# Quantized gated mixing followed by a top-two low-rank expert layer

A Trainium2 kernel in raw Bass, and a series of changes to it. Each change is traced through the code, then its result is given.

The kernel is one block of five hand-synchronised instruction streams over four batches of 256 rows, with eight PSUM banks `A[0]` to `A[7]`. It first scales and quantizes normalised rows and side rows in `q1`, using smoothing factors that gpsimd spreads into `diag` and the tensor engine broadcasts into PSUM for `smooth`, and repeats this with `q2`. Weights stream through the four-slot `raw` ring: sync loads a chunk, the scalar engine's `split` writes its high part and raises `s_whi`, and gpsimd's `lo` writes its low part and raises `s_wlo`, which lets sync refill the slot. The expert phase gathers routed rows, runs the gate, up and down products per tile, and scatters results to `yg`. Last, sync loads both result rows per token into `yr`, they are weighted by `share` and added to `xs_all`, and sync stores each batch.

## The inputs

The reference program's inputs, by name, type and shape:

~~~text
x: float32 [4, 256, 256]
fside_BxS2xS2_0: float32 [4, 256, 256]
ctx_1024: float32 [4, 256, 128]
g_xattn: float32 [1]
g_ffn: float32 [1]
L0_ffn_expert_wealth: float32 [8]
L0_ffn_conf_W: float32 [8, 256]
L0_ffn_conf_b: float32 [8]
L0_ffn_base_gate: float32 [256, 896]
L0_ffn_base_up: float32 [256, 896]
L0_ffn_base_down: float32 [896, 256]
L0_ffn_gate_A: float32 [8, 256, 64]
L0_ffn_gate_B: float32 [8, 64, 896]
L0_ffn_up_A: float32 [8, 256, 64]
L0_ffn_up_B: float32 [8, 64, 896]
L0_ffn_down_A: float32 [8, 896, 64]
L0_ffn_down_B: float32 [8, 64, 256]
~~~

## The kernel

This version passes the check below. Parts that the changes do not touch are left out, as marked.

~~~python
from contextlib import ExitStack
import concourse.bass as bass
from concourse import mybir
ALU = mybir.AluOpType
ACT = mybir.ActivationFunctionType
F32 = mybir.dt.float32
F32R = mybir.dt.float32r
I32 = mybir.dt.int32
U32 = mybir.dt.uint32
BF16 = mybir.dt.bfloat16
AX_X = mybir.AxisListType.X
P = 128
EPS = 1e-6
LN_EPS = 1e-5
QMAX = 127.0
ROUND = 1.5 * 2.0 ** 23
BIG = 3.0e38
GE = 2
def pair_tiles(pairs, groups):
    return (pairs + groups * (P - 1)) // P
def products_of(m):
    def split_product(outs, hi, lo, whi, wlo, first, last):
# ... lines 23 to 31 left out
def build(nc, x, fside, ctxw, g_xattn, g_ffn, wealth, conf_W, conf_b,
          base_gate, base_up, base_down, gate_A, gate_B, up_A, up_B, down_A, down_B, xn, gun, yg, out):
    NB, S, H = x.shape
    I2 = ctxw.shape[2]
    E, _, R = gate_A.shape
    I = base_gate.shape[1]
    ER = E * R
    SCALING = 16.0 / 64.0
    TB = S // P
    NT = NB * TB
    HC, EC, IC = H // P, ER // P, I // P
    IH = I // 2
    K = 2
    NG = K * NT
    PAIRS = NG * P
    G = E // GE
    GR = GE * R
    PT = pair_tiles(PAIRS, G)
# ... lines 50 to 53 left out
    with stack:
        def sem(name):
            return stack.enter_context(nc.semaphore(name))
        def sb(name, shape, dt=F32, scope=stack):
            return scope.enter_context(nc.sbuf_tensor(name, shape, dt))
        def ps(name, shape, dt=F32, scope=stack):
            return scope.enter_context(nc.psum_tensor(name, shape, dt))
# ... lines 61 to 71 left out
        RING, RW = 4, 512
# ... lines 73 to 84 left out
            def s1(name, shape, dt=F32):
                return sb(name, shape, dt, part1)
# ... lines 87 to 168 left out
            def s2(name, shape, dt=F32):
                return sb(name, shape, dt, part2)
# ... lines 171 to 191 left out
        with part3:
            yr = sb("yr", [P, K, NT, H], F32, part3)
        psum = ExitStack()
        with psum:
            A = [ps(f"bank{i}", [P, 512], F32, psum) for i in range(8)]
# ... lines 197 to 216 left out
        s_ratio, s_sq, s_srs = sem("s_ratio"), sem("s_sq"), sem("s_srs")
        s_diag, s_bc, s_smooth, s_am1, s_inv1 = sem("s_diag"), sem("s_bc"), sem("s_smooth"), sem("s_am1"), sem("s_inv1")
        s_scaled, s_clip, s_q1i, s_q1Tp, s_q1T = sem("s_scaled"), sem("s_clip"), sem("s_q1i"), sem("s_q1Tp"), sem("s_q1T")
        s_diagw, s_wbc, s_wrow, s_mm1, s_deq1 = sem("s_diagw"), sem("s_wbc"), sem("s_wrow"), sem("s_mm1"), sem("s_deq1")
# ... lines 221 to 236 left out
        d_xin, d_y = sem("d_xin"), sem("d_y")
        d_bin = [sem("d_bin0"), sem("d_bin1")]
        s_gadd, s_uadd = sem("s_gadd"), sem("s_uadd")
        s_direct = sem("s_direct")
        s_xT, s_xhi, s_xlo = sem("s_xT"), sem("s_xhi"), sem("s_xlo")
        s_A, s_xac, s_xaT, s_xahi, s_xalo = sem("s_A"), sem("s_xac"), sem("s_xaT"), sem("s_xahi"), sem("s_xalo")
        s_g, s_u, s_silu, s_h = sem("s_g"), sem("s_u"), sem("s_silu"), sem("s_h")
        s_hT, s_hhi, s_hlo = sem("s_hT"), sem("s_hhi"), sem("s_hlo")
        s_Wd = sem("s_Wd")
        s_down, s_zc, s_zT, s_zhi, s_zlo, s_y, s_yc = (sem("s_downp"), sem("s_zc"), sem("s_zT"), sem("s_zhi"), sem("s_zlo"),
                                                       sem("s_y"), sem("s_yc"))
        d_rows = [sem(f"d_rows{b}") for b in range(NB)]
        s_out1, s_outr, d_out = sem("s_out1"), sem("s_outr"), sem("d_out")
        chunks = []
        def view(n):
            return raw[:, n % RING, :]
        def add(moves, hi, lo, width):
            chunks.append((moves, hi, lo, width))
        def add_rows(source, hi, lo):
            for i in range(2):
                cols = slice(i * IH, (i + 1) * IH)
                add([(view(len(chunks))[:, 0:IH], source[:, cols])], hi[:, cols], lo[:, cols], IH)
        for gu, w in enumerate((base_gate, base_up)):
            for c in range(HC):
                add_rows(w[c * P:(c + 1) * P, :], Wbase_hi[:, gu, c, :], Wbase_lo[:, gu, c, :])
        CH_BASE = len(chunks)
        for c in range(HC):
            for gu, w in enumerate((gate_A, up_A)):
                add([(view(len(chunks)).rearrange("p (e r) -> p e r", e=E), w[:, c * P:(c + 1) * P, :].rearrange("e h r -> h e r"))],
                    WA_hi[:, c, gu].rearrange("p g r -> p (g r)"), WA_lo[:, c, gu].rearrange("p g r -> p (g r)"), ER)
        CH_A = len(chunks)
        for gu, w in enumerate((gate_B, up_B)):
            for g in range(G):
                add_rows(w[GE * g:GE * (g + 1)].rearrange("e r i -> (e r) i"), WB_hi[:, gu, g, :], WB_lo[:, gu, g, :])
        CH_B = len(chunks)
        for c in range(IC):
            add([(view(len(chunks)).rearrange("p (e r) -> p e r", e=E), down_A[:, c * P:(c + 1) * P, :].rearrange("e i r -> i e r"))],
                WdA_hi[:, c].rearrange("p g r -> p (g r)"), WdA_lo[:, c].rearrange("p g r -> p (g r)"), ER)
        CH_DA = len(chunks)
        for g in range(0, G, 2):
            add([(view(len(chunks)).rearrange("p (g h) -> p g h", g=2), down_B[GE * g:GE * (g + 2)].rearrange("(g a) r h -> (a r) g h", a=GE))],
                WdB_hi[:, g:g + 2, :].rearrange("p g h -> p (g h)"), WdB_lo[:, g:g + 2, :].rearrange("p g h -> p (g h)"), 2 * H)
        CH_1 = len(chunks)
        for c0 in range(0, IC, 2):
            c1 = min(c0 + 2, IC)
            w = (c1 - c0) * H
            add([(view(len(chunks))[:, 0:w].rearrange("p (c h) -> p c h", h=H),
                  base_down[c0 * P:c1 * P, :].rearrange("(c p) h -> p c h", p=P))],
                Wd_hi[:, c0:c1, 0:H], Wd_lo[:, c0:c1, 0:H], w)
        NCH = len(chunks)
        landed = []
        for n in range(NCH):
            landed.append((landed[n - RING] if n >= RING else 0) + 16 * len(chunks[n][0]))
        PRE = NT - 2
        def results(b, k):
            g0 = (k * NT + TB * b) * P
            return yg[g0:g0 + TB * P, :].rearrange("(t p) h -> p t h", p=P)
        block = stack.enter_context(nc.Block())
        @block.sync
        def _(sp):
            xv = x.rearrange("b (j p) h -> p (b j) h", p=P)
            for b in range(NB):
                sp.dma_start(xs_all[:, 2 * b:2 * b + 2, :], xv[:, 2 * b:2 * b + 2, :]).then_inc(d_x[b], 16)
            for n, (moves, _, _, _) in enumerate(chunks):
                if n >= RING:
                    sp.wait_ge(s_wlo, n - RING + 1)
                for dst, src in moves:
                    sp.dma_start(dst, src).then_inc(d_raw[n % RING], 16)
            sp.wait_ge(d_y, 16 * PT)
            for b in range(NB):
                for k in range(K):
                    sp.dma_start(yr[:, k, TB * b:TB * (b + 1), :], results(b, k)).then_inc(d_rows[b], 16)
            ov = out.rearrange("b (j p) h -> b p j h", p=P)
            for b in range(NB):
                sp.wait_ge(s_outr, TB * (b + 1))
                sp.dma_start(ov[b], xs_all[:, TB * b:TB * (b + 1), :]).then_inc(d_out, 16)
            sp.wait_ge(d_out, 16 * NB)
        @block.gpsimd
        def _(pool):
            g = nc.gpsimd
            g.memset(ident[:, :], 0.0).then_inc(s_zero, 1)
            g.memset(ones[:, :], 1.0).then_inc(s_ones, 1)
            pool.wait_ge(s_zero, 1)
            g.affine_select(out=ident[:, :], in_=ident[:, :], compare_op=ALU.not_equal, fill=1.0, base=0,
                            pattern=[[-1, P]], channel_multiplier=1).then_inc(s_ident, 1)
            pool.wait_ge(s_ident, 1)
            g.tensor_copy(identb[:, :], ident[:, :]).then_inc(s_identb, 1)
            g.memset(before[:, :], 1.0).then_inc(s_before0, 1)
            pool.wait_ge(s_before0, 1)
            g.affine_select(out=before[:, :], in_=before[:, :], compare_op=ALU.is_ge, fill=0.0, base=-1,
                            pattern=[[1, P]], channel_multiplier=-1).then_inc(s_before, 1)
            pool.wait_ge(s_before, 1)
            g.tensor_copy(beforeb[:, :], before[:, :]).then_inc(s_before, 1)
            g.memset(onesb[:, :], 1.0).then_inc(s_onesb, 1)
            for i, value in enumerate((ROUND, -ROUND)):
                g.memset(rounder[:, i:i + 1], value).then_inc(s_rounder, 1)
            for e in range(E):
# ... lines 334 to 337 left out
            def split_lo(n):
                _, hi, lo, width = chunks[n]
                src = raw[:, n % RING, 0:width]
                if n >= CH_1:
                    src = src.rearrange("p (c h) -> p c h", h=H)
                pool.wait_ge(s_whi, n + 1)
                g.tensor_tensor(lo, src, hi, ALU.subtract).then_inc(s_wlo, 1)
            lo_done = [0]
            def lo(count):
                for _ in range(count):
                    split_lo(lo_done[0])
                    lo_done[0] += 1
            def spread(n, factors):
                return (diag[:, 0:n, :], ident[:, :].unsqueeze(1).to_broadcast([P, n, P]), factors.unsqueeze(2).to_broadcast([P, n, P]),
                        ALU.mult)
            lo(4)
            pool.wait_ge(s_srs, 4)
            for b in range(NB):
                for w in range(2):
                    if b >= 1:
                        pool.wait_ge(s_bc, 2 * b - 1 + w)
                    g.tensor_tensor(diag[:, 2 * w:2 * w + 2, :], ident[:, :].unsqueeze(1).to_broadcast([P, HC, P]),
                                    s_rs[:, w, b, :].unsqueeze(2).to_broadcast([P, HC, P]), ALU.mult).then_inc(s_diag, 1)
            lo(4)
            for b in range(NB):
                pool.wait_ge(s_inv1, b + 1)
                if b == 0:
                    pool.wait_ge(s_bc, 2 * NB)
                else:
                    pool.wait_ge(s_wbc, b)
                g.tensor_tensor(*spread(2, sc1[:, b, 2:4])).then_inc(s_diagw, 1)
                lo(2)
            for b in range(NB):
                pool.wait_ge(s_sg, b + 1)
                g.tensor_tensor(q2[:, b, 0:2, :], hq[:, b % 2, :, 0:I2], hq[:, b % 2, :, I2:2 * I2], ALU.mult).then_inc(s_a, 1)
            pool.wait_ge(s_wbc, NB)
            pool.wait_ge(s_srs2, 1)
            for b in range(NB):
                if b >= 1:
                    pool.wait_ge(s_bc2, b)
                g.tensor_tensor(*spread(2, s_rs2[:, :, b])).then_inc(s_diag2, 1)
            lo(2)
            for b in range(NB):
                pool.wait_ge(s_inv2, b + 1)
                if b == 0:
                    pool.wait_ge(s_bc2, NB)
                else:
                    pool.wait_ge(s_cbc, b)
                g.tensor_tensor(*spread(2, sc2[:, b, 2:4])).then_inc(s_diagc, 1)
                lo(1)
            lo(CH_1 - lo_done[0])
            def gather(j):
                if j:
                    pool.wait_ge(s_xT, j)
                g.indirect_dma_start(out=xin[:, :], out_offset=None, in_=xn,
                                     in_offset=bass.IndirectOffsetOnAxis(ap=tok[:, j:j + 1], axis=0)).then_inc(d_xin, 16)
            def gather_base(j):
                if j >= 3:
                    pool.wait_ge(s_gadd, j - 1)
                    pool.wait_ge(s_uadd, j - 1)
                g.indirect_dma_start(out=bin_[:, j % 2].rearrange("p a i -> p (a i)"), out_offset=None, in_=gun,
                                     in_offset=bass.IndirectOffsetOnAxis(ap=tok[:, j:j + 1], axis=0)).then_inc(d_bin[j % 2], 16)
            def scatter(j):
                pool.wait_ge(s_yc, j + 1)
                g.indirect_dma_start(out=yg, out_offset=bass.IndirectOffsetOnAxis(ap=dest[:, j:j + 1], axis=0),
                                     in_=yb[:, :], in_offset=None).then_inc(d_y, 16)
            pool.wait_ge(s_plan, 1)
            pool.wait_ge(d_xn, 16 * NB)
            pool.wait_ge(s_share, 3)
            gather(0)
            gather(1)
            for i in range(2):
                pool.wait_ge(d_bn[i], 16 * NT // 2)
            pool.wait_ge(s_direct, 1)
            gather_base(1)
            gather_base(2)
            for n in range(CH_1, NCH):
                split_lo(n)
            for j in range(1, PT + 3):
                if 2 <= j < PT:
                    gather(j)
                if 3 <= j < PT:
                    gather_base(j)
                if j >= 3:
                    scatter(j - 3)
        @block.scalar
        def _(act):
            a = nc.scalar
            wv = fside.rearrange("b (j p) h -> p b j h", p=P)
            cv = ctxw.rearrange("b (j p) h -> p b j h", p=P)
            for b in range(NB):
                a.dma_start(q1[:, 2:4, b, :], wv[:, b]).then_inc(d_w[b], 16)
            for b in range(NB):
                a.dma_start(q2[:, b, 2:4, :], cv[:, b]).then_inc(d_c, 16)
            a.dma_start(cW[:, :], conf_W).then_inc(d_small, 16)
            a.dma_start(rows[:, 0, :], conf_b.rearrange("(a e) -> a e", a=1).to_broadcast([P, E])).then_inc(d_small, 16)
            a.dma_start(rows[:, 1, :], wealth.rearrange("(a e) -> a e", a=1).to_broadcast([P, E])).then_inc(d_small, 16)
            a.dma_start(gin[:, 0:1], g_xattn.rearrange("(a e) -> a e", a=1).to_broadcast([P, 1])).then_inc(d_small, 16)
            a.dma_start(gin[:, 1:2], g_ffn.rearrange("(a e) -> a e", a=1).to_broadcast([P, 1])).then_inc(d_small, 16)
            def split(count, end=CH_1):
                for _ in range(count):
                    if done[0] >= end:
                        break
                    n = done[0]
                    _, hi, _, width = chunks[n]
                    src = raw[:, n % RING, 0:width]
                    if n >= CH_1:
                        src = src.rearrange("p (c h) -> p c h", h=H)
                    act.wait_ge(d_raw[n % RING], landed[n])
                    a.copy(hi, src).then_inc(s_whi, 1)
                    done[0] += 1
            done = [0]
            act.wait_ge(s_var, 1)
            a.activation(rstd[:, :], mv[:, :, 1], ACT.Sqrt).then_inc(s_std, 1)
            split(4)
            act.wait_ge(s_ratio, 1)
            a.activation(s_rs[:, 1], tmp8[:, :, :], ACT.Sqrt).then_inc(s_sq, 1)
            split(4)
            def integers(b, clip, read, made, to, frm):
                act.wait_ge(clip, b + 1)
                if b >= 2:
                    act.wait_ge(read, b - 1)
                a.activation(to, frm, ACT.Identity, bias=rounder[:, 1:2]).then_inc(made, 1)
            def row_copy(b, made, used, copied):
                act.wait_ge(made, b + 1)
                if b >= 2:
                    act.wait_ge(used, b - 1)
                a.copy(wrow[:, b % 2, :], A[6 + b % 2][:, 0:S]).then_inc(copied, 1)
            act.wait_ge(s_rounder, 2)
            a.activation(warm[:, :], ones[:, 0:1], ACT.Silu).then_inc(s_warm, 1)
            for step in range(NB + 2):
                if step < NB:
                    for i in range(4):
                        act.wait_ge(s_inv1, step + 1)
                        a.activation(q1[:, i, step, :], q1[:, i, step, :], ACT.Identity, scale=inv1[:, step, i:i + 1],
                                     bias=rounder[:, 0:1]).then_inc(s_scaled, 1)
                b = step - 1
                if 0 <= b < NB:
                    integers(b, s_clip, s_q1Tp, s_q1i, q1i[:, b % 2], q1[:, :, b, :])
                    split(1)
                b = step - 2
                if 0 <= b < NB:
                    row_copy(b, s_wbc, s_deq1, s_wrow)
                    split(1)
            for b in range(NB):
                act.wait_ge(s_deq1, b + 1)
                a.activation(hq[:, b % 2, :, 0:I2], hq[:, b % 2, :, 0:I2], ACT.Silu).then_inc(s_sg, 1)
            act.wait_ge(d_small, 80)
            a.activation(gates[:, :], gin[:, :], ACT.Tanh).then_inc(s_gate, 1)
            split(2)
            act.wait_ge(s_ratio2, 1)
            a.activation(s_rs2[:, 1], tmp4[:, :], ACT.Sqrt).then_inc(s_sq2, 1)
            for step in range(NB + 2):
                if step < NB:
                    for i in range(4):
                        act.wait_ge(s_inv2, step + 1)
                        a.activation(q2[:, step, i, :], q2[:, step, i, :], ACT.Identity, scale=inv2[:, step, i:i + 1],
                                     bias=rounder[:, 0:1]).then_inc(s_scaled2, 1)
                b = step - 1
                if 0 <= b < NB:
                    integers(b, s_clip2, s_q2Tp, s_q2i, q2i[:, b % 2], q2[:, b])
                b = step - 2
                if 0 <= b < NB:
# ... lines 501 to 505 left out
                    if b < 2:
                        split(2)
            def x2_hi(b):
                act.wait_ge(s_x2Tp, b + 1)
                a.dma_start(xn[b * S:(b + 1) * S, :].rearrange("(t p) h -> p t h", p=P), q1[:, 0:2, b, :]).then_inc(d_xn, 16)
                a.copy(x2T_hi[:, b].rearrange("p c s -> p (c s)"), X2[b][:, :]).then_inc(s_x2hi, 1)
            act.wait_ge(s_q2i, NB)
            for b in range(NB):
                act.wait_ge(s_var2, b + 1)
                a.activation(rstd2[:, TB * b:TB * (b + 1)], mv2[:, TB * b:TB * (b + 1), 1], ACT.Sqrt).then_inc(s_std2, 1)
                if b >= 1:
                    x2_hi(b - 1)
                split(2)
            def base_out(t):
                for gu, (made, copied, pp) in enumerate(((s_bg, s_bgc, pG), (s_bu, s_buc, pU))):
                    act.wait_ge(made, t + 1)
                    if t >= 2 and gu == 0:
                        act.wait_ge(d_bn[t % 2], 16 * (t // 2))
                    elif t == 0 and gu == 0:
                        act.wait_ge(s_x1, NB)
                    a.copy(brow[:, t % 2, gu].rearrange("p (a i) -> p a i", a=2), pp[:, :, 0:IH]).then_inc(copied, 1)
# ... lines 527 to 535 left out
            a.activation(bids[:, :, :], bids[:, :, :], ACT.Sigmoid).then_inc(s_sig, 1)
            split(2)
            base_out(1)
            split(2)
            base_out(2)
            act.wait_ge(s_dif, 1)
            a.activation(share[:, 0, :], dif[:, :], ACT.Sigmoid).then_inc(s_share, 1)
            a.activation(share[:, 1, :], dif[:, :], ACT.Sigmoid, scale=-1.0).then_inc(s_share, 1)
            for t in range(3, PRE):
                split(3)
                base_out(t)
            split(CH_1)
# ... lines 548 to 550 left out
            def x_hi(j):
                act.wait_ge(s_xT, j + 1)
                if not (isinstance(j, int) and j == 0):
                    act.wait_ge(s_A, j)
                if isinstance(j, int) and j == 1:
                    act.wait_ge(s_direct, 1)
                a.copy(xT_hi[:, :, :].rearrange("p c q -> p (c q)"), pX[:, 0:H]).then_inc(s_xhi, 1)
            def xa_hi(j, first=False):
                act.wait_ge(s_xaT, j + 1)
                if not first:
                    act.wait_ge(s_u, j)
                a.copy(xaT_hi[:, :, :].rearrange("p a q -> p (a q)"), pX[:, H:H + 2 * P]).then_inc(s_xahi, 1)
            def group(j):
                src = gid[0:1, j:j + 1] if isinstance(j, int) else gid[0:1, bass.ds(j, 1)]
                return act.value_load(src, min_val=0, max_val=G - 1)
            def down_A_group(j, i, g):
                if isinstance(j, int) and j == 0:
                    act.wait_ge(s_wlo, CH_DA)
                else:
                    act.wait_ge(s_down, j)
                to, w = ((Wd_hi, WdA_hi), (Wd_lo, WdA_lo))[i]
                a.copy(to[:, :, H:H + GR], w[:, :, bass.ds(g, 1), :].rearrange("p c a r -> p c (a r)")).then_inc(s_Wd, 1)
            def silu(j):
                act.wait_ge(s_gadd, j + 1)
                a.activation(gb[:, :], gb[:, :], ACT.Silu).then_inc(s_silu, 1)
            def h_hi(j, first=False):
                act.wait_ge(s_hT, j + 1)
                if not first:
                    act.wait_ge(s_down, j)
                a.copy(hT_hi[:, :, :].rearrange("p c q -> p (c q)"),
                       pT[:, :, :].rearrange("p a q -> p (a q)")[:, 0:I]).then_inc(s_hhi, 1)
            def z_hi(j, first=False):
                act.wait_ge(s_zT, j + 1)
                if not first:
                    act.wait_ge(s_y, j)
                a.copy(zT_hi[:, :], pX[:, 0:P]).then_inc(s_zhi, 1)
# ... lines 587 to 605 left out
            for i in range(2):
                act.wait_ge(d_bn[i], 16 * NT // 2)
            split(NCH - CH_1, NCH)
            tile(0, back=False, back2=False)
            tile(1, back2=False)
            tile(2, back3=False)
            with act.Fori(3, PT - 1) as j:
                tile(j)
            tile(PT - 1, last=True)
            g = group(PT - 1)
            h_hi(PT - 1)
            z_hi(PT - 2)
            down_A_group(PT - 1, 0, g)
            down_A_group(PT - 1, 1, g)
            z_hi(PT - 1)
        @block.vector
        def _(dve):
            v = nc.vector
            chains = [0]
            s_chain = sem("s_chain")
            def link(ins):
                ins.then_inc(s_chain, 1)
                chains[0] += 1
                dve.wait_ge(s_chain, chains[0])
            for t in range(NT):
                dve.wait_ge(d_x[t // TB], 16)
                v.bn_stats(bst[:, t, :], xs_all[:, t, :]).then_inc(s_stat, 1)
            for t in range(NT):
                dve.wait_ge(s_stat, t + 1)
                ins = v.bn_aggr(mv[:, t, :], bst[:, t, :])
            link(ins)
            v.tensor_scalar(mv[:, :, 1], mv[:, :, 1], LN_EPS, None, ALU.add).then_inc(s_var, 1)
            for b in range(NB):
                dve.wait_ge(s_wT, b + 1)
# ... lines 640 to 644 left out
            for t in range(NT):
                v.tensor_scalar(q1[:, t % TB, t // TB, :], xs_all[:, t, :], mv[:, t, 0:1], rstd[:, t:t + 1],
                                ALU.subtract, ALU.mult).then_inc(s_xn, 1)
            for b in range(NB):
# ... lines 649 to 656 left out
            dve.wait_ge(s_srs, 2)
            v.tensor_tensor(tmp8[:, :, :], amx[:, 0], tmp8[:, :, :], ALU.mult).then_inc(s_ratio, 1)
            for b in range(NB):
                dve.wait_ge(s_cT, b // 2 + 1)
                v.tensor_reduce(amx2[:, 1, b:b + 1], A[6 + b // 2][:, (b % 2) * S:(b % 2 + 1) * S], AX_X, ALU.max,
                                apply_absolute_value=True).then_inc(s_camax, 1)
            dve.wait_ge(s_sq, 1)
            v.tensor_scalar(s_rs[:, 1], s_rs[:, 1], EPS, None, ALU.max).then_inc(s_srs, 1)
            dve.wait_ge(s_srs, 3)
            v.reciprocal(s_rs[:, 0], s_rs[:, 1]).then_inc(s_srs, 1)
            dve.wait_ge(s_srs, 4)
            def smooth(b):
                dve.wait_ge(s_bc, 2 * b + 2)
                dve.wait_ge(s_xn, NT)
                dve.wait_ge(d_w[b], 16)
                for w in range(2):
                    qv = q1[:, 2 * w:2 * w + 2, b, :]
                    v.tensor_tensor(qv, qv, A[b][:, w * H:(w + 1) * H].unsqueeze(1).to_broadcast([P, 2, H]), ALU.mult).then_inc(s_smooth, 1)
                dve.wait_ge(s_smooth, 2 * b + 2)
                v.tensor_reduce(am1[:, b, :], q1[:, :, b, :], AX_X, ALU.max, apply_absolute_value=True).then_inc(s_am1, 1)
                dve.wait_ge(s_am1, b + 1)
                scales(am1[:, b, :], inv1[:, b, :], sc1[:, b, :], s_inv1, b)
            def scales(am, inv, sc, s_inv, b):
                link(v.tensor_scalar(am, am, EPS, None, ALU.max))
                v.tensor_scalar(sc, am, 1.0 / QMAX, None, ALU.mult)
                link(v.reciprocal(inv, am))
                v.tensor_scalar(inv, inv, QMAX, None, ALU.mult).then_inc(s_inv, 1)
            def clip1(b):
                dve.wait_ge(s_scaled, 4 * b + 4)
                qf = q1[:, :, b, :]
                v.tensor_scalar(qf, qf, ROUND + QMAX, ROUND - QMAX, ALU.min, ALU.max).then_inc(s_clip, 1)
            def q1T_copy(b):
                dve.wait_ge(s_q1Tp, b + 1)
                if b >= 2:
                    dve.wait_ge(s_mm1, b - 1)
                v.tensor_copy(q1T[:, b % 2].rearrange("p a c s -> p (a c s)"), Ab[b % 2][:, :]).then_inc(s_q1T, 1)
# ... lines 693 to 721 left out
            def smooth2(b):
                dve.wait_ge(s_bc2, b + 1)
                dve.wait_ge(d_c, 16 * NB)
                link(v.tensor_tensor(q2[:, b].rearrange("p (w j) q -> p w j q", w=2), q2[:, b].rearrange("p (w j) q -> p w j q", w=2),
                                     A[b][:, 0:2 * I2].rearrange("p (w q) -> p w q", w=2).unsqueeze(2).to_broadcast([P, 2, 2, I2]),
                                     ALU.mult))
                link(v.tensor_reduce(am2[:, b, :], q2[:, b], AX_X, ALU.max, apply_absolute_value=True))
# ... lines 729 to 733 left out
            def clip2(b):
                dve.wait_ge(s_scaled2, 4 * b + 4)
                qf = q2[:, b].rearrange("p i h -> p (i h)")
                v.tensor_scalar(qf, qf, ROUND + QMAX, ROUND - QMAX, ALU.min, ALU.max).then_inc(s_clip2, 1)
            def x1_norm(b):
                dve.wait_ge(s_std2, b + 1)
                rs = rstd2[:, TB * b:TB * (b + 1)]
                link(v.reciprocal(rs, rs))
                for t in range(TB * b, TB * (b + 1)):
                    v.tensor_scalar(q1[:, t % TB, t // TB, :], xs_all[:, t, :], mv2[:, t, 0:1], rstd2[:, t:t + 1],
                                    ALU.subtract, ALU.mult).then_inc(s_x2, 1)
            def x2_lo(b):
                dve.wait_ge(s_x2hi, b + 1)
                v.tensor_tensor(x2T_lo[:, b].rearrange("p c s -> p (c s)"), X2[b][:, :],
                                x2T_hi[:, b].rearrange("p c s -> p (c s)"), ALU.subtract).then_inc(s_x2lo, 1)
            def x1_rows(b):
# ... lines 750 to 757 left out
                xv_ = xs_all[:, 2 * b:2 * b + 2, :]
                v.tensor_tensor(xv_, xv_, hq[:, b % 2], ALU.add).then_inc(s_x1, 1)
                dve.wait_ge(s_x1, b + 1)
                for t in range(TB * b, TB * (b + 1)):
# ... lines 762 to 766 left out
                vs = mv2[:, TB * b:TB * (b + 1), 1]
                v.tensor_scalar(vs, vs, LN_EPS, None, ALU.add).then_inc(s_var2, 1)
            for step in range(NB + 5):
                if step < NB:
# ... lines 771 to 784 left out
            def row(r):
                return rows[:, r, :].unsqueeze(1).to_broadcast([P, NT, E])
            def per_tile(ap):
                return ap.unsqueeze(2).to_broadcast([P, NT, E])
            dve.wait_ge(s_conf, 1)
            dve.wait_ge(d_small, 80)
            v.tensor_tensor(bids[:, :, :], A[4][:, 0:NT * E].rearrange("p (t e) -> p t e", t=NT), row(0), ALU.add).then_inc(s_logit, 1)
            dve.wait_ge(s_sig, 1)
            dve.wait_ge(s_down1, E)
# ... lines 794 to 816 left out
            CNT = NG * G
            def floor_of(out_, in_, plus):
                link(v.tensor_scalar(out_, in_, 1.0 / P, plus - 0.5 + 0.5 / P, ALU.mult, ALU.add))
                link(v.tensor_scalar(out_, out_, ROUND, ROUND, ALU.add, ALU.subtract))
# ... lines 821 to 832 left out
            v.tensor_tensor(atrow[:, :, :], prow[:, :].unsqueeze(2).to_broadcast([P, NG, P]),
                            fcol[:, :].unsqueeze(1).to_broadcast([P, NG, P]), ALU.is_equal).then_inc(s_atrow, 1)
            link(v.tensor_tensor(attile[:, :, :], ptile[:, :].unsqueeze(2).to_broadcast([P, NG, PT]),
                                 fcol[:, 0:PT].unsqueeze(1).to_broadcast([P, NG, PT]), ALU.is_equal))
# ... lines 837 to 857 left out
            dve.wait_ge(s_share, 2)
            v.tensor_scalar(share[:, :, :], share[:, :, :], gates[:, 1:2], None, ALU.mult).then_inc(s_share, 1)
            dve.wait_ge(s_plan, 1)
            dve.wait_ge(s_share, 3)
            dve.wait_ge(d_xn, 16 * NB)
            def x_lo(j):
                dve.wait_ge(s_xhi, j + 1)
                v.tensor_tensor(xT_lo[:, :, :].rearrange("p c q -> p (c q)"), pX[:, 0:H],
                                xT_hi[:, :, :].rearrange("p c q -> p (c q)"), ALU.subtract).then_inc(s_xlo, 1)
            def mask_of(j, a):
                m_ = mask[:, j, :] if isinstance(j, int) else mask[:, bass.ds(j, 1), :].rearrange("p a e -> p (a e)")
                if a == 1:
                    return m_.unsqueeze(2).to_broadcast([P, GE, R])
                return m_.unsqueeze(1).unsqueeze(3).to_broadcast([P, a, GE, R])
            def xa_mask(j, first=False):
                dve.wait_ge(s_A, j + 1)
                if not first:
                    dve.wait_ge(s_xaT, j)
                v.tensor_tensor(xa[:, :, :, :], pX[:, H:2 * H].rearrange("p (a e r) -> p a e r", a=2, e=GE), mask_of(j, 2),
                                ALU.mult).then_inc(s_xac, 1)
            def z_mask(j, first=False):
                dve.wait_ge(s_down, j + 1)
                if not first:
                    dve.wait_ge(s_zT, j)
                v.tensor_tensor(zb[:, :, :], pY[:, H:H + GR].rearrange("p (e r) -> p e r", e=GE), mask_of(j, 1),
                                ALU.mult).then_inc(s_zc, 1)
            def xa_lo(j):
                dve.wait_ge(s_xahi, j + 1)
                v.tensor_tensor(xaT_lo[:, :, :].rearrange("p a q -> p (a q)"), pX[:, H:H + 2 * P],
                                xaT_hi[:, :, :].rearrange("p a q -> p (a q)"), ALU.subtract).then_inc(s_xalo, 1)
            def halves(ap):
                return ap.rearrange("p (a i) -> p a i", a=2)
            def g_add(j, slot, first=False):
                dve.wait_ge(s_g, j + 1)
                if first:
                    v.tensor_copy(halves(gb[:, :]), pG[:, :, 0:IH]).then_inc(s_gadd, 1)
                    return
                dve.wait_ge(d_bin[slot], 8 * j + (0, 8)[slot])
                dve.wait_ge(s_h, j)
                v.tensor_tensor(halves(gb[:, :]), pG[:, :, 0:IH], halves(bin_[:, slot, 0, :]), ALU.add).then_inc(s_gadd, 1)
            def u_add(j, slot, first=False):
                dve.wait_ge(s_u, j + 1)
                if first:
                    v.tensor_copy(halves(hbuf[:, :]), pU[:, :, 0:IH]).then_inc(s_uadd, 1)
                    return
                dve.wait_ge(s_hT, j)
                v.tensor_tensor(halves(hbuf[:, :]), pU[:, :, 0:IH], halves(bin_[:, slot, 1, :]), ALU.add).then_inc(s_uadd, 1)
            def h_mul(j):
                dve.wait_ge(s_silu, j + 1)
                dve.wait_ge(s_uadd, j + 1)
                v.tensor_tensor(hbuf[:, :], hbuf[:, :], gb[:, :], ALU.mult).then_inc(s_h, 1)
            def h_lo(j):
                dve.wait_ge(s_hhi, j + 1)
                v.tensor_tensor(hT_lo[:, :, :].rearrange("p c q -> p (c q)"),
                                pT[:, :, :].rearrange("p a q -> p (a q)")[:, 0:I],
                                hT_hi[:, :, :].rearrange("p c q -> p (c q)"), ALU.subtract).then_inc(s_hlo, 1)
            def z_lo(j):
                dve.wait_ge(s_zhi, j + 1)
                v.tensor_tensor(zT_lo[:, :], pX[:, 0:P], zT_hi[:, :], ALU.subtract).then_inc(s_zlo, 1)
            def y_copy(j, first=False):
                dve.wait_ge(s_y, j + 1)
                if not first:
                    dve.wait_ge(d_y, 16 * j)
                v.tensor_copy(yb[:, :], pY[:, 0:H]).then_inc(s_yc, 1)
# ... lines 922 to 947 left out
            with dve.Fori(4, PT - 2, 2) as j:
                tile(j, 0)
                tile(j + 1, 1)
            tile(PT - 1, (PT - 1) % 2, last=True)
            z_lo(PT - 2)
            h_lo(PT - 1)
            y_copy(PT - 2)
            z_mask(PT - 1)
            z_lo(PT - 1)
            y_copy(PT - 1)
            for b in range(NB):
                dve.wait_ge(d_rows[b], 16 * K)
                for k, done in enumerate((s_out1, s_outr)):
                    for t in range(TB * b, TB * (b + 1)):
                        if k:
                            dve.wait_ge(s_out1, t + 1)
                        v.scalar_tensor_tensor(out=xs_all[:, t, :], in0=yr[:, k, t, :], scalar=share[:, k, t:t + 1],
                                               in1=xs_all[:, t, :], op0=ALU.mult, op1=ALU.add).then_inc(done, 1)
        @block.tensor
        def _(pe):
            m = nc.tensor
            pe.wait_ge(s_ident, 1)
            pe.wait_ge(s_identb, 1)
            pe.wait_ge(s_ones, 1)
            for b in range(NB):
                pe.wait_ge(d_w[b], 16)
                for c in range(HC):
                    for j in range(TB):
                        ins = m.transpose(A[4 + b][:, c * S + j * P:c * S + (j + 1) * P], q1[:, 2 + j, b, c * P:(c + 1) * P], ident[:, :])
                ins.then_inc(s_wT, 1)
# ... lines 978 to 982 left out
                ins.then_inc(s_xT1, 1)
            for b in range(NB):
                pe.wait_ge(d_c, 16 * NB)
                pe.wait_ge(s_wamax, NB)
                for j in range(TB):
                    ins = m.transpose(A[6 + b // 2][:, (b % 2) * S + j * P:(b % 2) * S + (j + 1) * P], q2[:, b, 2 + j, :], ident[:, :])
                if b % 2:
                    ins.then_inc(s_cT, 1)
            pe.wait_ge(s_xamax, NB)
            for b in range(NB):
                for w in range(2):
                    pe.wait_ge(s_diag, 2 * b + w + 1)
                    m.matmul(A[b][:, w * H:(w + 1) * H], ones[:, :], diag[:, 2 * w:2 * w + 2, :].rearrange("p a q -> p (a q)"),
                             start=True, stop=True).then_inc(s_bc, 1)
            pe.wait_ge(s_camax, NB)
            def products1(b):
                pe.wait_ge(s_q1T, b + 1)
                if b >= 2:
                    pe.wait_ge(s_deq1, b - 1)
                for j in range(TB):
                    for c in range(HC):
                        ins = m.matmul(A[4 + b % 2][:, j * S:(j + 1) * S], q1T[:, b % 2, 0, c, j * P:(j + 1) * P],
                                       q1T[:, b % 2, 1, c, :], start=(c == 0), stop=(c == HC - 1))
                ins.then_inc(s_mm1, 1)
            for b in range(NB):
# ... lines 1008 to 1019 left out
                if b >= 2:
                    pe.wait_ge(s_wrow, b - 1)
                m.matmul(A[6 + b % 2][:, 0:S], ones[:, :], diag[:, 0:2, :].rearrange("p a q -> p (a q)"), start=True, stop=True).then_inc(s_wbc, 1)
            products1(NB - 1)
            pe.wait_ge(s_wrow, NB)
# ... lines 1025 to 1030 left out
            for b in range(NB):
                pe.wait_ge(s_diag2, b + 1)
                m.matmul(A[b][:, 0:2 * I2], ones[:, :], diag[:, 0:2, :].rearrange("p a q -> p (a q)"), start=True, stop=True).then_inc(s_bc2, 1)
            def products2(b):
                pe.wait_ge(s_q2T, b + 1)
# ... lines 1036 to 1041 left out
            for b in range(NB):
# ... lines 1043 to 1051 left out
                if b >= 2:
                    pe.wait_ge(s_crow, b - 1)
                m.matmul(A[6 + b % 2][:, 0:S], ones[:, :], diag[:, 0:2, :].rearrange("p a q -> p (a q)"), start=True, stop=True).then_inc(s_cbc, 1)
            products2(NB - 1)
            pe.wait_ge(d_small, 80)
# ... lines 1057 to 1080 left out
            def base_product(gu, c, x_hi, x_lo, last):
                pp = (pG, pU)[gu]
                return split_product([pp[:, i, 0:IH] for i in range(2)], x_hi, x_lo,
                                     [Wbase_hi[:, gu, c, i * IH:(i + 1) * IH] for i in range(2)],
                                     [Wbase_lo[:, gu, c, i * IH:(i + 1) * IH] for i in range(2)], c == 0, last)
# ... lines 1086 to 1101 left out
            for b in range(NB):
                pe.wait_ge(s_x2lo, max(b + 1, 3) if b % 2 else b + 1)
                logits(b)
            pe.wait_ge(s_confTc, NB)
# ... lines 1106 to 1113 left out
            CNT = NG * G
# ... lines 1115 to 1132 left out
            def group(j):
                src = gid[0:1, j:j + 1] if isinstance(j, int) else gid[0:1, bass.ds(j, 1)]
                return pe.value_load(src, min_val=0, max_val=G - 1)
            def x_T(j, first=False):
                pe.wait_ge(d_xin, 16 * (j + 1))
                for c in range(HC):
                    ins = m.transpose(pX[:, c * P:(c + 1) * P], xin[:, c * P:(c + 1) * P], ident[:, :])
                ins.then_inc(s_xT, 1)
            def project_A(j, e, first=False):
                pe.wait_ge(s_xlo, j + 1)
                for c in range(HC):
                    wsl = [w[:, c, :, bass.ds(e, 1), :].rearrange("p a g r -> p a (g r)") for w in (WA_hi, WA_lo)]
                    ins = split_product([pX[:, H:2 * H].rearrange("p (a r) -> p a r", a=2)], xT_hi[:, c, :], xT_lo[:, c, :],
                                        [wsl[0]], [wsl[1]], c == 0, c == HC - 1)
                ins.then_inc(s_A, 1)
            def xa_T(j):
                pe.wait_ge(s_xac, j + 1)
                for gu in range(2):
                    ins = m.transpose(pX[:, H + gu * P:H + (gu + 1) * P], xa[:, gu].rearrange("p e r -> p (e r)"), ident[:, :])
                ins.then_inc(s_xaT, 1)
# ... lines 1153 to 1187 left out
            def z_T(j):
                pe.wait_ge(s_zc, j + 1)
                m.transpose(pX[:, 0:P], zb[:, :, :].rearrange("p e r -> p (e r)"), ident[:, :]).then_inc(s_zT, 1)
            def down_B_products(j, e):
                pe.wait_ge(s_zlo, j + 1)
                wsl = [w[:, bass.ds(e, 1), :].rearrange("p a w -> p (a w)") for w in (WdB_hi, WdB_lo)]
                split_product([pY[:, 0:H]], zT_hi[:, :], zT_lo[:, :], [wsl[0]], [wsl[1]], False, True).then_inc(s_y, 1)
# ... lines 1195 to 1241 left out
_INS = ['x', 'fside_BxS2xS2_0', 'ctx_1024', 'g_xattn', 'g_ffn', 'L0_ffn_expert_wealth', 'L0_ffn_conf_W', 'L0_ffn_conf_b',
        'L0_ffn_base_gate', 'L0_ffn_base_up', 'L0_ffn_base_down', 'L0_ffn_gate_A', 'L0_ffn_gate_B', 'L0_ffn_up_A',
        'L0_ffn_up_B', 'L0_ffn_down_A', 'L0_ffn_down_B']
def kernel(**inputs):
# ... lines 1246 to 1251 left out
    for name in _INS:
        a = _np.ascontiguousarray(inputs[name])
        arrays[f"in_{name}_dram"] = a
        args.append(nc.dram_tensor(f"in_{name}_dram", a.shape, _mybir.dt.from_np(a.dtype), kind="ExternalInput").ap())
# ... lines 1256 to 1258 left out
    for name, rows, cols in (("normed", tokens, shape[2]), ("base_products", tokens, 2 * inputs['L0_ffn_base_gate'].shape[1]),
                             ("results", pairs + 128 * tiles, shape[2])):
        args.append(nc.dram_tensor(name, [rows, cols], _mybir.dt.float32, kind="Internal").ap())
    args.append(nc.dram_tensor("out_0_dram", shape, _mybir.dt.from_np(_np.dtype('float32')), kind="ExternalOutput").ap())
# ... lines 1263 to 1266 left out
~~~

## The check

Each version is built for the chip and then run in the instruction-level simulator with its race detector on. The run must end, and the outputs must be finite and agree with the reference within bounds. A version can fail by a data race (a PSUM bank conflict among them), a semaphore race, a deadlock, NaN or inf, wrong values, a read of memory that it has not written, or a refusal by the build. The simulator fills memory that was never written with NaN and refuses most reads of bytes that still belong to an earlier tile.

## Change 1, to the kernel above

~~~diff
--- before.py
+++ after.py
@@ -246,7 +246,8 @@
         s_down, s_zc, s_zT, s_zhi, s_zlo, s_y, s_yc = (sem("s_downp"), sem("s_zc"), sem("s_zT"), sem("s_zhi"), sem("s_zlo"),
                                                        sem("s_y"), sem("s_yc"))
         d_rows = [sem(f"d_rows{b}") for b in range(NB)]
-        s_out1, s_outr, d_out = sem("s_out1"), sem("s_outr"), sem("d_out")
+        s_out1, s_second, d_out = sem("s_out1"), sem("s_second"), sem("d_out")
+        s_sum = [sem(f"s_sum{b}") for b in range(NB)]
         chunks = []
         def view(n):
             return raw[:, n % RING, :]
@@ -308,7 +309,7 @@
                     sp.dma_start(yr[:, k, TB * b:TB * (b + 1), :], results(b, k)).then_inc(d_rows[b], 16)
             ov = out.rearrange("b (j p) h -> b p j h", p=P)
             for b in range(NB):
-                sp.wait_ge(s_outr, TB * (b + 1))
+                sp.wait_ge(s_sum[b], 1)
                 sp.dma_start(ov[b], xs_all[:, TB * b:TB * (b + 1), :]).then_inc(d_out, 16)
             sp.wait_ge(d_out, 16 * NB)
         @block.gpsimd
@@ -420,6 +421,11 @@
                     gather_base(j)
                 if j >= 3:
                     scatter(j - 3)
+            for b in range(0, NB, 2):
+                pool.wait_ge(s_out1, TB * (b + 1))
+                pool.wait_ge(s_second, TB * (b + 1))
+                bt = slice(TB * b, TB * (b + 1))
+                g.tensor_tensor(xs_all[:, bt, :], xs_all[:, bt, :], yr[:, 1, bt, :], ALU.add).then_inc(s_sum[b], 1)
         @block.scalar
         def _(act):
             a = nc.scalar
@@ -618,6 +624,9 @@
             down_A_group(PT - 1, 0, g)
             down_A_group(PT - 1, 1, g)
             z_hi(PT - 1)
+            for t in range(NT):
+                act.wait_ge(d_rows[t // TB], 16 * K)
+                a.activation(yr[:, 1, t, :], yr[:, 1, t, :], ACT.Copy, scale=share[:, 1, t:t + 1]).then_inc(s_second, 1)
         @block.vector
         def _(dve):
             v = nc.vector
@@ -666,10 +675,10 @@
             v.reciprocal(s_rs[:, 0], s_rs[:, 1]).then_inc(s_srs, 1)
             dve.wait_ge(s_srs, 4)
             def smooth(b):
-                dve.wait_ge(s_bc, 2 * b + 2)
                 dve.wait_ge(s_xn, NT)
                 dve.wait_ge(d_w[b], 16)
                 for w in range(2):
+                    dve.wait_ge(s_bc, 2 * b + 1 + w)
                     qv = q1[:, 2 * w:2 * w + 2, b, :]
                     v.tensor_tensor(qv, qv, A[b][:, w * H:(w + 1) * H].unsqueeze(1).to_broadcast([P, 2, H]), ALU.mult).then_inc(s_smooth, 1)
                 dve.wait_ge(s_smooth, 2 * b + 2)
@@ -957,12 +966,14 @@
             y_copy(PT - 1)
             for b in range(NB):
                 dve.wait_ge(d_rows[b], 16 * K)
-                for k, done in enumerate((s_out1, s_outr)):
-                    for t in range(TB * b, TB * (b + 1)):
-                        if k:
-                            dve.wait_ge(s_out1, t + 1)
-                        v.scalar_tensor_tensor(out=xs_all[:, t, :], in0=yr[:, k, t, :], scalar=share[:, k, t:t + 1],
-                                               in1=xs_all[:, t, :], op0=ALU.mult, op1=ALU.add).then_inc(done, 1)
+                for t in range(TB * b, TB * (b + 1)):
+                    v.scalar_tensor_tensor(out=xs_all[:, t, :], in0=yr[:, 0, t, :], scalar=share[:, 0, t:t + 1],
+                                           in1=xs_all[:, t, :], op0=ALU.mult, op1=ALU.add).then_inc(s_out1, 1)
+                if b % 2:
+                    dve.wait_ge(s_out1, TB * (b + 1))
+                    dve.wait_ge(s_second, TB * (b + 1))
+                    bt = slice(TB * b, TB * (b + 1))
+                    v.tensor_tensor(xs_all[:, bt, :], xs_all[:, bt, :], yr[:, 1, bt, :], ALU.add).then_inc(s_sum[b], 1)
         @block.tensor
         def _(pe):
             m = nc.tensor
~~~

The change scales the second result rows on the scalar engine, splits their addition to `xs_all` between gpsimd and vector, and makes `smooth` wait on `s_bc` separately for each `w`. Two things are to be checked: whether the tensor engine never writes bank `A[b]` while `smooth` reads it, and whether each `s_sum[b]` is raised once, after both addends in `xs_all` and `yr` are final.

The tensor engine's factor loop writes `A[b][:, w * H:(w + 1) * H]`, so w = 0 and w = 1 fill the two halves of one 512-column fp32 bank. Each matmul adds 1 to `s_bc`. In `smooth(0)` the w = 0 multiply now waits for `s_bc` at 1 in place of 2, then reads `A[0][:, 0:H]`. The second matmul's own wait is for `s_diag` 2, which gpsimd raises for b = 0 after `s_srs` 4 and behind nothing in `smooth`, and it writes `A[0][:, H:2 * H]` on the same 128 partitions.

Nothing orders that write against the read. The Trainium skill, "PSUM — Partial Sum Buffer", states that two engines on one bank and quadrant collide even on disjoint columns. The columns differ here, yet the bank is shared, so the first place breaks at bank 0.

At the output end gpsimd raises `s_sum[0]` and `s_sum[2]`, and vector raises `s_sum[1]` and `s_sum[3]`, once each. Each add waits for `s_out1` and `s_second` at `TB * (b + 1)`, so that place holds. The version has a data race between the second factor matmul and the first multiply of `smooth`.

Verdict: it fails with a data race.

Result: the version failed with a data race.

~~~text
PsumBankConflict: PSUM bank conflict (core 0): DVE READ(bank0) and the earlier PE WRITE(bank0) both use PSUM bank 0, partitions 0-31, and nothing orders them: the earlier instruction is PE instruction #42 and engine DVE is only synchronized with PE instructions through #41. Two engines may not access one 2048-byte PSUM bank within the same 32-partition quadrant at the same time, reads included and whether or not their bytes overlap (here partitions 0-127 on PE and 0-127 on DVE): the bank is one single-ported RAM per partition and the hardware does not arbitrate. On trn2 the NEFF runs to completion and NRT reports TRAINIUM_NC_ERROR_TYPE_PSUM_COLLISION (NRT_EXEC_COMPLETED_WITH_ERR, code 1004), a colliding read can return corrupted data and a colliding Activation or DVE write is mostly dropped; measured for every pairing of a PE write, an Activation read or write and a DVE read or write in one block, clean across quadrants and across banks. Order the two with a semaphore wait, or put them on different banks. (neuron-cc's scheduler fences such pairs, in a pass concourse does not run; Tile serializes the accesses to each PSUM bank.)
[cut]
~~~

## Change 2, to the kernel above

~~~diff
--- before.py
+++ after.py
@@ -291,6 +291,8 @@
         def results(b, k):
             g0 = (k * NT + TB * b) * P
             return yg[g0:g0 + TB * P, :].rearrange("(t p) h -> p t h", p=P)
+        def factors_bank(b, w):
+            return A[4] if b == 0 and w == 1 else A[b]
         block = stack.enter_context(nc.Block())
         @block.sync
         def _(sp):
@@ -366,7 +368,7 @@
                 else:
                     pool.wait_ge(s_wbc, b)
                 g.tensor_tensor(*spread(2, sc1[:, b, 2:4])).then_inc(s_diagw, 1)
-                lo(2)
+                lo(1 if b < 2 else 3)
             for b in range(NB):
                 pool.wait_ge(s_sg, b + 1)
                 g.tensor_tensor(q2[:, b, 0:2, :], hq[:, b % 2, :, 0:I2], hq[:, b % 2, :, I2:2 * I2], ALU.mult).then_inc(s_a, 1)
@@ -670,8 +672,9 @@
                 dve.wait_ge(s_xn, NT)
                 dve.wait_ge(d_w[b], 16)
                 for w in range(2):
+                    dve.wait_ge(s_bc, 2 * b + 1 + w if b == 0 else 2 * b + 2)
                     qv = q1[:, 2 * w:2 * w + 2, b, :]
-                    v.tensor_tensor(qv, qv, A[b][:, w * H:(w + 1) * H].unsqueeze(1).to_broadcast([P, 2, H]), ALU.mult).then_inc(s_smooth, 1)
+                    v.tensor_tensor(qv, qv, factors_bank(b, w)[:, w * H:(w + 1) * H].unsqueeze(1).to_broadcast([P, 2, H]), ALU.mult).then_inc(s_smooth, 1)
                 dve.wait_ge(s_smooth, 2 * b + 2)
                 v.tensor_reduce(am1[:, b, :], q1[:, :, b, :], AX_X, ALU.max, apply_absolute_value=True).then_inc(s_am1, 1)
                 dve.wait_ge(s_am1, b + 1)
@@ -992,7 +995,7 @@
             for b in range(NB):
                 for w in range(2):
                     pe.wait_ge(s_diag, 2 * b + w + 1)
-                    m.matmul(A[b][:, w * H:(w + 1) * H], ones[:, :], diag[:, 2 * w:2 * w + 2, :].rearrange("p a q -> p (a q)"),
+                    m.matmul(factors_bank(b, w)[:, w * H:(w + 1) * H], ones[:, :], diag[:, 2 * w:2 * w + 2, :].rearrange("p a q -> p (a q)"),
                              start=True, stop=True).then_inc(s_bc, 1)
             pe.wait_ge(s_camax, NB)
             def products1(b):
~~~

The change routes the factor product for `b == 0`, `w == 1` through `A[4]` in both the matmul and `smooth`, adds an `s_bc` wait for each `w`, and redistributes the `lo` calls. Two things are to be checked: whether `A[4]` is free when that matmul writes it and is read before `products1(0)` overwrites it, and whether the `lo` counts keep the `raw` ring moving.

`A[4]` first holds the side-row transposes that raise `s_wT`. The tensor engine passes `pe.wait_ge(s_wamax, NB)` before the factor loop, and its matmuls also wait on `s_diag`, which gpsimd raises after `s_srs` 4. Vector makes that fourth increment after its `s_wT` section, on a strict FIFO queue. The b = 0, w = 1 matmul then writes `A[4][:, H:2 * H]` and raises `s_bc` to 2.

`smooth(0)` waits for `s_bc` 2 at its top and reads the same bank and columns through `factors_bank`. `products1(0)` writes `A[4]` only after `s_q1T` 1. Vector raises that in `q1T_copy(0)`, which needs integers made from rows scaled after `s_inv1` 1, the end of `smooth(0)`. The read is over by then.

gpsimd's `lo` totals are 9, 10, 13 and 16 after the four passes. Splits stand at 9, 11, 13, 15 and 16 after steps 1 to 5, and split c needs c - 4 `lo` calls. Split 13 needs 9 from pass 0. Split 15 needs 11 and follows `row_copy(2)`, which needs pass 2's `s_diagw`. Pass 3's need, split 16, follows `s_wbc` 4, already fed. Both queues advance.

Verdict: it passes the check.

Result: the version passed the check.

## Change 3, on top of change 2

~~~diff
--- before.py
+++ after.py
@@ -668,7 +668,6 @@
             v.reciprocal(s_rs[:, 0], s_rs[:, 1]).then_inc(s_srs, 1)
             dve.wait_ge(s_srs, 4)
             def smooth(b):
-                dve.wait_ge(s_bc, 2 * b + 2)
                 dve.wait_ge(s_xn, NT)
                 dve.wait_ge(d_w[b], 16)
                 for w in range(2):
~~~

The change removes the wait for `s_bc` at `2 * b + 2` from the top of `smooth`, leaving the `s_bc` wait inside the `w` loop. Two things are to be checked: whether that remaining wait covers the matmul behind each read of `factors_bank(b, w)`, and whether no bank is written by the tensor engine while `smooth` reads it.

The wait left in the loop is `dve.wait_ge(s_bc, 2 * b + 1 + w if b == 0 else 2 * b + 2)`. Each factor matmul adds 1 to `s_bc` in the order b, then w. For b = 0 the thresholds are 1 for `A[0][:, 0:H]` and 2 for `A[4][:, H:2 * H]`. For b = 1, 2 and 3 both multiplies wait for 4, 6 and 8. The Trainium skill, "TensorE: Matmul & The Clock Gate", states that matmuls complete in program order, so each count covers the product being read.

For b of 1 and above, the threshold in the loop equals the removed one. For b = 0, w = 1 it is also 2, as the removed one was. Only the w = 0 multiply of `smooth(0)` has a lower threshold than before, 1 in place of 2.

The matmul into batch 0's factors that can now run beside it is number 2, and `factors_bank(0, 1)` sends that to `A[4]` while vector reads `A[0]`. These are different banks, so no collision arises. For b = 1 to 3 both matmuls into `A[b]` are complete before either read. `products1(0)` reuses `A[4]` only after `s_q1T` 1, which vector raises later on its own FIFO queue.

Verdict: it passes the check.

Result: the version passed the check.

## Change 4, to the kernel above

~~~diff
--- before.py
+++ after.py
@@ -246,7 +246,8 @@
         s_down, s_zc, s_zT, s_zhi, s_zlo, s_y, s_yc = (sem("s_downp"), sem("s_zc"), sem("s_zT"), sem("s_zhi"), sem("s_zlo"),
                                                        sem("s_y"), sem("s_yc"))
         d_rows = [sem(f"d_rows{b}") for b in range(NB)]
-        s_out1, s_outr, d_out = sem("s_out1"), sem("s_outr"), sem("d_out")
+        s_out1, s_second, d_out = sem("s_out1"), sem("s_second"), sem("d_out")
+        s_sum = [sem(f"s_sum{b}") for b in range(NB)]
         chunks = []
         def view(n):
             return raw[:, n % RING, :]
@@ -308,7 +309,7 @@
                     sp.dma_start(yr[:, k, TB * b:TB * (b + 1), :], results(b, k)).then_inc(d_rows[b], 16)
             ov = out.rearrange("b (j p) h -> b p j h", p=P)
             for b in range(NB):
-                sp.wait_ge(s_outr, TB * (b + 1))
+                sp.wait_ge(s_sum[b], 1)
                 sp.dma_start(ov[b], xs_all[:, TB * b:TB * (b + 1), :]).then_inc(d_out, 16)
             sp.wait_ge(d_out, 16 * NB)
         @block.gpsimd
@@ -420,6 +421,11 @@
                     gather_base(j)
                 if j >= 3:
                     scatter(j - 3)
+            for b in range(0, NB, 2):
+                pool.wait_ge(s_out1, TB * (b + 1))
+                pool.wait_ge(s_second, TB * (b + 1))
+                bt = slice(TB * b, TB * (b + 1))
+                g.tensor_tensor(xs_all[:, bt, :], xs_all[:, bt, :], yr[:, 1, bt, :], ALU.add).then_inc(s_sum[b], 1)
         @block.scalar
         def _(act):
             a = nc.scalar
@@ -618,6 +624,9 @@
             down_A_group(PT - 1, 0, g)
             down_A_group(PT - 1, 1, g)
             z_hi(PT - 1)
+            for t in range(NT):
+                act.wait_ge(d_rows[t // TB], 16 * K)
+                a.activation(yr[:, 1, t, :], yr[:, 1, t, :], ACT.Copy, scale=share[:, 1, t:t + 1]).then_inc(s_second, 1)
         @block.vector
         def _(dve):
             v = nc.vector
@@ -670,6 +679,7 @@
                 dve.wait_ge(s_xn, NT)
                 dve.wait_ge(d_w[b], 16)
                 for w in range(2):
+                    dve.wait_ge(s_bc, 2 * b + 1 + w)
                     qv = q1[:, 2 * w:2 * w + 2, b, :]
                     v.tensor_tensor(qv, qv, A[b][:, w * H:(w + 1) * H].unsqueeze(1).to_broadcast([P, 2, H]), ALU.mult).then_inc(s_smooth, 1)
                 dve.wait_ge(s_smooth, 2 * b + 2)
@@ -957,12 +967,14 @@
             y_copy(PT - 1)
             for b in range(NB):
                 dve.wait_ge(d_rows[b], 16 * K)
-                for k, done in enumerate((s_out1, s_outr)):
-                    for t in range(TB * b, TB * (b + 1)):
-                        if k:
-                            dve.wait_ge(s_out1, t + 1)
-                        v.scalar_tensor_tensor(out=xs_all[:, t, :], in0=yr[:, k, t, :], scalar=share[:, k, t:t + 1],
-                                               in1=xs_all[:, t, :], op0=ALU.mult, op1=ALU.add).then_inc(done, 1)
+                for t in range(TB * b, TB * (b + 1)):
+                    v.scalar_tensor_tensor(out=xs_all[:, t, :], in0=yr[:, 0, t, :], scalar=share[:, 0, t:t + 1],
+                                           in1=xs_all[:, t, :], op0=ALU.mult, op1=ALU.add).then_inc(s_out1, 1)
+                if b % 2:
+                    dve.wait_ge(s_out1, TB * (b + 1))
+                    dve.wait_ge(s_second, TB * (b + 1))
+                    bt = slice(TB * b, TB * (b + 1))
+                    v.tensor_tensor(xs_all[:, bt, :], xs_all[:, bt, :], yr[:, 1, bt, :], ALU.add).then_inc(s_sum[b], 1)
         @block.tensor
         def _(pe):
             m = nc.tensor
~~~

The change scales the second result rows on the scalar engine, splits their addition to `xs_all` between gpsimd and vector, and adds an `s_bc` wait for each `w` inside `smooth`. Two things are to be checked: whether the scalar engine reads `share[:, 1]` only after its final scaling, and whether each `s_sum[b]` is raised once, after `s_out1` and `s_second` cover that batch's rows.

The scalar engine writes both halves of `share` and raises `s_share` to 2. Vector waits for 2, multiplies `share` by `gates[:, 1:2]` and raises it to 3. The new activation waits only for `d_rows[t // TB]` at 32. Sync starts those loads after `d_y` reaches `16 * PT`, and gpsimd issues every scatter behind `pool.wait_ge(s_share, 3)`. So a landed row implies the final scaling, and 32 means both loads of that batch are complete. The in-place write touches `yr[:, 1]`, while vector's multiply-add reads `yr[:, 0]`.

`s_out1` and `s_second` each gain 1 per row block, 8 in all, from FIFO queues. gpsimd adds batches 0 and 2 after counts 2 and 6; vector adds batches 1 and 3 after counts 4 and 8. Each add covers its own two blocks of `xs_all`, and each `s_sum[b]` rises once before sync's store. Vector waits on nothing from gpsimd here, so no circle forms.

In `smooth` the kept wait for `2 * b + 2` already covers the added `2 * b + 1 + w`, so both matmuls into `A[b]` precede either read.

Verdict: it passes the check.

Result: the version passed the check.
